# A change to a kernel

A Trainium2 kernel in Tile for eight cores. Each change is traced through the code before it is run; then its result is given, and at the end why.

## The inputs

From the reference program:

~~~python
kernel_name = 'mk_seq_postln_d1_jaxref_r8_44db34'
~~~

The reference program's inputs, by name, type and shape, before any split over the cores:

~~~text
L0_attn_hidden_states: bfloat16 [2, 1024, 512]
L0_attn_up_w: bfloat16 [128, 512]
L0_attn_gate_w: bfloat16 [128, 512]
L0_attn_local_point: bfloat16 [128]
L0_attn_local_approx_output: bfloat16 [512, 128]
L0_attn_fuse_weight: bfloat16 [512, 128, 6]
L0_attn_discount_factor: bfloat16 [6]
L0_attn_ffn_gate_w: bfloat16 [1248, 512]
L0_attn_ffn_up_w: bfloat16 [1248, 512]
L0_attn_ffn_down_w: bfloat16 [512, 1248]
L0_ffn_c1_w: bfloat16 [16, 512]
L0_ffn_c2_w: bfloat16 [1792, 16]
L0_ffn_w1: bfloat16 [1792, 512]
L0_ffn_w2t: bfloat16 [1792, 512]
~~~

## The kernel

This version passes the check below.

~~~python
import concourse.bass as bass
from concourse import mybir
from concourse.masks import make_identity
from concourse.replica_groups import get_dma_mask_from_physical, logical_to_physical_core_id
from concourse.libnrt import PhysicalAddress
BF = mybir.dt.bfloat16
F32 = mybir.dt.float32
ACT = mybir.ActivationFunctionType
OP = mybir.AluOpType
AX = mybir.AxisListType
def input_shard_spec():
    return {"L0_attn_hidden_states": (None, ("core_a", "core_b", "hbm"), None)}
def kernel(tc, ins, outs):
    nc = tc.nc
    out = outs[0]
    H, S, F, G, I = 512, 128, 1248, 6, 1792
    hs = ins["L0_attn_hidden_states"]
    gw, uw, lp = ins["L0_attn_gate_w"], ins["L0_attn_up_w"], ins["L0_attn_local_point"]
    lao, fuse, disc = ins["L0_attn_local_approx_output"], ins["L0_attn_fuse_weight"], ins["L0_attn_discount_factor"]
    fg, fu, fd = ins["L0_attn_ffn_gate_w"], ins["L0_attn_ffn_up_w"], ins["L0_attn_ffn_down_w"]
    c1, c2, w1, w2 = ins["L0_ffn_c1_w"], ins["L0_ffn_c2_w"], ins["L0_ffn_w1"], ins["L0_ffn_w2t"]
    with (
        tc.sbuf_pool(name="const", bufs=1) as cp,
        tc.sbuf_pool(name="work", bufs=3) as wp,
        tc.sbuf_pool(name="small", bufs=4) as sp,
        tc.psum_pool(name="acc", bufs=2) as accp,
        tc.psum_pool(name="mm", bufs=4) as mmp,
        tc.psum_pool(name="tp", bufs=2) as tpp,
    ):
        xT = cp.tile([128, 4, 256], BF, name="xT")
        gwT = cp.tile([128, 4, S], BF, name="gwT")
        uwT = cp.tile([128, 4, S], BF, name="uwT")
        laoT = cp.tile([128, 1, H], BF, name="laoT")
        fgT = cp.tile([128, 4, F], BF, name="fgT")
        fuT = cp.tile([128, 4, F], BF, name="fuT")
        fdT = cp.tile([128, 10, H], BF, name="fdT")
        c1T = cp.tile([128, 4, 16], BF, name="c1T")
        w1T = cp.tile([128, 4, I], BF, name="w1T")
        w2n = cp.tile([128, 14, H], BF, name="w2n")
        fun = cp.tile([128, 4, S, G], BF, name="fun")
        c2n = cp.tile([128, 14, 16], BF, name="c2n")
        lpb = cp.tile([128, 1], BF, name="lpb")
        dcb = cp.tile([128, G], BF, name="dcb")
        T = nc.sync.dma_start_transpose
        T(out=xT[:], in_=hs[:, :, :].rearrange("b t h -> (b t) h"))
        T(out=fgT[:, :, 0:256], in_=fg[0:256, :])
        T(out=fuT[:, :, 0:256], in_=fu[0:256, :])
        T(out=gwT[:], in_=gw[:, :])
        T(out=uwT[:], in_=uw[:, :])
        nc.gpsimd.dma_start(out=lpb[:], in_=lp.rearrange("(p o) -> p o", o=1))
        nc.gpsimd.dma_start(out=dcb[:], in_=disc[:].unsqueeze(0).to_broadcast([128, G]))
        for f0, f1 in ((256, 640), (640, 1248)):
            T(out=fgT[:, :, f0:f1], in_=fg[f0:f1, :])
            T(out=fuT[:, :, f0:f1], in_=fu[f0:f1, :])
        nc.scalar.dma_start(out=fun[:], in_=fuse.rearrange("(j p) s g -> p j s g", p=128))
        nc.scalar.dma_start(out=c2n[:], in_=c2.rearrange("(j p) r -> p j r", p=128))
        T(out=laoT[:], in_=lao[:, :])
        T(out=fdT[:, 0:9, :], in_=fd[:, 0:1152])
        T(out=fdT[:, 9:10, :], in_=fd[:, 1120:1248])
        T(out=c1T[:], in_=c1[:, :])
        w2v = w2.rearrange("(j p) d -> p j d", p=128)
        for i0, i1 in ((0, 512), (512, 1024), (1024, 1792)):
            T(out=w1T[:, :, i0:i1], in_=w1[i0:i1, :])
        nc.sync.dma_start(out=w2n[:, 0:8, :], in_=w2v[:, 0:8, :])
        nc.sync.dma_start(out=w2n[:, 8:14, :], in_=w2v[:, 8:14, :])
        ident = cp.tile([128, 128], BF, name="ident")
        make_identity(nc, ident[:])
        e6 = cp.tile([128, G], F32, name="e6")
        nc.scalar.activation(out=e6[:], in_=dcb[:], func=ACT.Exp, scale=-1.0)
        nh = cp.tile([128, 1], F32, name="nh")
        nc.vector.memset(nh[:], -0.5)
        lpf = cp.tile([128, 1], F32, name="lpf")
        nc.vector.tensor_copy(out=lpf[:], in_=lpb[:])
        c2x = cp.tile([128, 14, 48], BF, name="c2x")
        nc.gpsimd.memset(c2x[:], 0.0)
        nc.vector.tensor_copy(out=c2x[:, :, 0:16], in_=c2n[:])
        nc.vector.tensor_copy(out=c2x[:, :, 32:48], in_=c2n[:])
        c1x = cp.tile([128, 4, 48], BF, name="c1x")
        nc.gpsimd.memset(c1x[:], 0.0)
        nc.vector.tensor_copy(out=c1x[:, :, 0:16], in_=c1T[:])
        nc.vector.tensor_copy(out=c1x[:, :, 32:48], in_=c1T[:])
        wz = cp.tile([128, 512], BF, name="wz")
        nc.vector.memset(wz[:], 0.0)
        pw = mmp.tile([128, 512], F32, name="pw", tag="mm")
        for _ in range(11):
            nc.tensor.matmul(pw[:], lhsT=wz[:, 0:128], rhs=wz[:], start=True, stop=True)
        tm = cp.tile([128, 7, 256], BF, name="tm")
        def s_path():
            ps = mmp.tile([128, 2, 256], F32, name="ps", tag="mm")
            for k in range(4):
                nc.tensor.matmul(ps[:, 0, :], lhsT=gwT[:, k, :], rhs=xT[:, k, :], start=(k == 0), stop=(k == 3))
            for k in range(4):
                nc.tensor.matmul(ps[:, 1, :], lhsT=uwT[:, k, :], rhs=xT[:, k, :], start=(k == 0), stop=(k == 3))
            d = cp.tile([128, 256], F32, name="d")
            nc.vector.tensor_scalar(out=d[:], in0=ps[:, 0, :], scalar1=lpf[:], scalar2=None, op0=OP.subtract)
            nc.scalar.copy(out=tm[:, 6, :], in_=ps[:, 1, :])
            d2 = cp.tile([128, 256], F32, name="d2")
            nc.vector.tensor_tensor(out=d2[:], in0=d[:], in1=d[:], op=OP.mult)
            dk = cp.tile([128, 256], F32, name="dk")
            nc.vector.scalar_tensor_tensor(out=dk[:], in0=d2[:], scalar=6.25, in1=d[:], op0=OP.is_le, op1=OP.mult)
            prev = None
            for m in range(G):
                q = cp.tile([128, 256], F32, name=f"q{m}")
                if m == 0:
                    nc.vector.tensor_tensor(out=q[:], in0=ps[:, 1, :], in1=d[:], op=OP.mult)
                else:
                    nc.vector.tensor_tensor(out=q[:], in0=prev[:], in1=(dk if m == 4 else d)[:], op=OP.mult)
                nc.scalar.activation(out=tm[:, m, :], in_=q[:], func=ACT.Copy, scale=e6[:, m:m + 1])
                prev = q
        act = cp.tile([128, 10, 256], BF, name="act")
        for f in range(10):
            f0 = f * 128 if f < 9 else 1120
            pf = mmp.tile([128, 2, 256], F32, name="pf", tag="mm")
            for k in range(4):
                nc.tensor.matmul(pf[:, 0, :], lhsT=fgT[:, k, f0:f0 + 128], rhs=xT[:, k, :], start=(k == 0), stop=(k == 3))
            for k in range(4):
                nc.tensor.matmul(pf[:, 1, :], lhsT=fuT[:, k, f0:f0 + 128], rhs=xT[:, k, :], start=(k == 0), stop=(k == 3))
            sg = wp.tile([128, 256], F32, name="sg")
            nc.scalar.activation(out=sg[:], in_=pf[:, 0, :], func=ACT.Silu)
            nc.vector.tensor_tensor(out=act[:, f, :], in0=sg[:], in1=pf[:, 1, :], op=OP.mult)
            if f == 9:
                nc.vector.memset(act[0:32, f, :], 0.0)
            if f == 1:
                s_path()
        fuT6 = cp.tile([128, G, H], BF, name="fuT6")
        for g in range(G):
            pt = tpp.tile([128, 512], BF, name="pt", tag="tp")
            for j in range(4):
                nc.tensor.transpose(pt[:, j * 128:(j + 1) * 128], fun[:, j, :, g], ident[:])
            if g % 2:
                nc.vector.tensor_copy(out=fuT6[:, g, :], in_=pt[:])
            else:
                nc.scalar.copy(out=fuT6[:, g, :], in_=pt[:])
        c2T = cp.tile([48, I], BF, name="c2T")
        for c in range(4):
            n = 4 if c < 3 else 2
            pt = tpp.tile([128, 512], BF, name="pt", tag="tp")
            for j in range(n):
                nc.tensor.transpose(pt[0:48, j * 128:(j + 1) * 128], c2x[:, c * 4 + j, :], ident[:])
            nc.scalar.copy(out=c2T[:, c * 512:c * 512 + n * 128], in_=pt[0:48, 0:n * 128])
        accs = []
        for t in range(2):
            acc = accp.tile([128, 512], F32, name="acc", tag="acc")
            accs.append(acc)
            tok = slice(t * 128, (t + 1) * 128)
            nc.tensor.matmul(acc[:], lhsT=tm[:, 6, tok], rhs=laoT[:, 0, :], start=True, stop=False)
            for k in range(4):
                nc.tensor.matmul(acc[:, k * 128:(k + 1) * 128], lhsT=xT[:, k, tok], rhs=ident[:], start=False, stop=False)
            for m in range(G):
                nc.tensor.matmul(acc[:], lhsT=tm[:, m, tok], rhs=fuT6[:, m, :], start=False, stop=False)
            for f in range(10):
                nc.tensor.matmul(acc[:], lhsT=act[:, f, tok], rhs=fdT[:, f, :], start=False, stop=(f == 9))
        def layernorm(acc, dst):
            st = sp.tile([128, 6], F32, name="st")
            nc.vector.bn_stats(out=st[:], in_=acc[:])
            mv = sp.tile([128, 2], F32, name="mv")
            nc.vector.bn_aggr(out=mv[:], in_=st[:])
            rs = sp.tile([128, 1], F32, name="rs")
            ve = sp.tile([128, 1], F32, name="ve")
            nc.vector.tensor_scalar(out=ve[:], in0=mv[:, 1:2], scalar1=1e-5, scalar2=None, op0=OP.add)
            nc.gpsimd.tensor_tensor(out=rs[:], in0=ve[:], in1=nh[:], op=OP.pow)
            nc.vector.tensor_scalar(out=dst, in0=acc[:], scalar1=mv[:, 0:1], scalar2=rs[:], op0=OP.subtract, op1=OP.mult)
        ys = cp.tile([128, 2, H], BF, name="ys")
        zs, xlTs = [], []
        for t in range(2):
            xl = wp.tile([128, H], BF, name="xl")
            layernorm(accs[t], xl[:])
            pt = tpp.tile([128, 512], BF, name="pt", tag="tp")
            for k in range(4):
                nc.tensor.transpose(pt[:, k * 128:(k + 1) * 128], xl[:, k * 128:(k + 1) * 128], ident[:])
            xlT = wp.tile([128, 4, 128], BF, name="xlT")
            nc.scalar.copy(out=xlT[:], in_=pt[:])
            pz = mmp.tile([128, 512], F32, name="pz", tag="mm")
            for k in range(4):
                nc.tensor.matmul(pz[0:48, 0:128], lhsT=c1x[:, k, :], rhs=xlT[:, k, :], start=(k == 0), stop=(k == 3))
            z = wp.tile([48, 128], BF, name="z")
            nc.vector.tensor_copy(out=z[:], in_=pz[0:48, 0:128])
            nc.vector.tensor_tensor(out=z[32:48, :], in0=pz[32:48, 0:128], in1=z[32:48, :], op=OP.subtract)
            zs.append(z)
            xlTs.append(xlT)
        for t in range(2):
            z, xlT = zs[t], xlTs[t]
            acc = accp.tile([128, 512], F32, name="acc", tag="acc")
            hm = cp.tile([128, I], BF, name=f"hm{t}")
            if t == 0:
                hm0 = hm
            hmT = wp.tile([128, 14, 128], BF, name="hmT")
            for c in range(4):
                n = 512 if c < 3 else 256
                cs = slice(c * 512, c * 512 + n)
                pi = mmp.tile([128, 512], F32, name="pi", tag="mm")
                nc.tensor.matmul(pi[:, 0:n], lhsT=z[:], rhs=c2T[:, cs], start=True, stop=True)
                ph = mmp.tile([128, 512], F32, name="ph", tag="mm")
                for k in range(4):
                    nc.tensor.matmul(ph[:, 0:n], lhsT=xlT[:, k, :], rhs=w1T[:, k, cs], start=(k == 0), stop=(k == 3))
                bm = sp.tile([128, 16], F32, name="bm")
                piv = pi[:, 0:n].rearrange("p (b i) -> p b i", i=32)
                nc.vector.tensor_reduce(out=bm[:, 0:n // 32], in_=piv, axis=AX.X, op=OP.max)
                mk = wp.tile([128, 512], BF, name="mk")
                nc.vector.tensor_tensor(out=mk[:, 0:n].rearrange("p (b i) -> p b i", i=32), in0=piv,
                                        in1=bm[:, 0:n // 32].unsqueeze(2).to_broadcast([128, n // 32, 32]), op=OP.is_ge)
                hr = wp.tile([128, 512], BF, name="hr")
                nc.scalar.activation(out=hr[:, 0:n], in_=ph[:, 0:n], func=ACT.Relu)
                nc.vector.tensor_tensor(out=hm[:, cs], in0=hr[:, 0:n], in1=mk[:, 0:n], op=OP.mult)
                pt = tpp.tile([128, 512], BF, name="pt", tag="tp")
                for j in range(n // 128):
                    nc.tensor.transpose(pt[:, j * 128:(j + 1) * 128], hm[:, c * 512 + j * 128:c * 512 + (j + 1) * 128], ident[:])
                nc.scalar.copy(out=hmT[:, c * 4:c * 4 + n // 128, :].rearrange("p j t -> p (j t)"), in_=pt[:, 0:n])
                for j in range(n // 128):
                    jj = c * 4 + j
                    nc.tensor.matmul(acc[:], lhsT=hmT[:, jj, :], rhs=w2n[:, jj, :], start=(jj == 0), stop=(jj == 13))
                if c == 0:
                    for k in range(4):
                        nc.tensor.matmul(acc[:, k * 128:(k + 1) * 128], lhsT=xlT[:, k, :], rhs=ident[:], start=False, stop=False)
            layernorm(acc, ys[:, t, :])
        every = [cp.tile([128, 8, H], BF, name=f"every{t}") for t in range(2)]
        for t in range(2):
            nc.vector.tensor_copy(out=every[t][:, 0, 0:1], in_=hm0[:, 0:1])
        with tc.collective(replica_groups=[list(range(8))], shared_outs=[e[:] for e in every], sems=2) as cc:
            for t in range(2):
                ov = out[t, :, :].rearrange("(r p) d -> p r d", p=128)
                for arm in tc.SwitchCoreId([mybir.EngineType.Pool, mybir.EngineType.SP], n=128):
                    rank = arm.logical % 8
                    base = arm.logical - rank
                    dst = logical_to_physical_core_id(base)
                    masks = [get_dma_mask_from_physical(logical_to_physical_core_id(base + r), dst) for r in range(1, 8)]
                    if rank == 0:
                        nc.sync.dma_start(out=ov[:, 0, :], in_=ys[:, t, :])
                        if t == 0:
                            cc.wait_entry_barrier(synchronizes=[every[t][:]])
                        cc.wait_inc(cc.sems[t], sum(m.bit_count() for m in masks), acquire=[every[t][:]])
                        nc.sync.dma_start(out=ov[:, 1:8, :], in_=every[t][:, 1:8, :])
                    else:
                        pa = PhysicalAddress.from_phys(dst, node_id=arm.node_id_4)
                        assert pa.rid == arm.pa.rid
                        cc.remote_dma(every[t][:, rank, :], ys[:, t, :], remote_sem=cc.sems[t], pid=pa.pnc,
                                      routing_id=pa.rid, dma_engine_mask=masks[rank - 1])
~~~

## The check

Each version is built for the chip and then run in the instruction-level simulator with its race detector on. The run must end, and the outputs must be finite and agree with the reference within bounds. A version can fail by a data race, a semaphore race, a deadlock, NaN or inf, wrong values, a read of memory that it has not written, or a refusal by the build. The simulator fills memory that was never written with NaN and refuses most reads of bytes that still belong to an earlier tile. Tile gives a tile its slot at its first write; tiles of one tag take their slots in the order in which the code first writes them, while other ready work may be reordered; a deadlock over slots is found when the kernel is built.

## Change 1, to the kernel above

~~~diff
--- before.py
+++ after.py
@@ -8,12 +8,15 @@
 ACT = mybir.ActivationFunctionType
 OP = mybir.AluOpType
 AX = mybir.AxisListType
+ENG = mybir.EngineType
 def input_shard_spec():
     return {"L0_attn_hidden_states": (None, ("core_a", "core_b", "hbm"), None)}
 def kernel(tc, ins, outs):
     nc = tc.nc
     out = outs[0]
     H, S, F, G, I = 512, 128, 1248, 6, 1792
+    NB = 14
+    CH = NB * 32
     hs = ins["L0_attn_hidden_states"]
     gw, uw, lp = ins["L0_attn_gate_w"], ins["L0_attn_up_w"], ins["L0_attn_local_point"]
     lao, fuse, disc = ins["L0_attn_local_approx_output"], ins["L0_attn_fuse_weight"], ins["L0_attn_discount_factor"]
@@ -26,204 +29,227 @@
         tc.psum_pool(name="acc", bufs=2) as accp,
         tc.psum_pool(name="mm", bufs=4) as mmp,
         tc.psum_pool(name="tp", bufs=2) as tpp,
+        tc.manual_schedule(engines={ENG.PE, ENG.SP}),
     ):
-        xT = cp.tile([128, 4, 256], BF, name="xT")
-        gwT = cp.tile([128, 4, S], BF, name="gwT")
-        uwT = cp.tile([128, 4, S], BF, name="uwT")
-        laoT = cp.tile([128, 1, H], BF, name="laoT")
-        fgT = cp.tile([128, 4, F], BF, name="fgT")
-        fuT = cp.tile([128, 4, F], BF, name="fuT")
-        fdT = cp.tile([128, 10, H], BF, name="fdT")
-        c1T = cp.tile([128, 4, 16], BF, name="c1T")
-        w1T = cp.tile([128, 4, I], BF, name="w1T")
-        w2n = cp.tile([128, 14, H], BF, name="w2n")
-        fun = cp.tile([128, 4, S, G], BF, name="fun")
-        c2n = cp.tile([128, 14, 16], BF, name="c2n")
-        lpb = cp.tile([128, 1], BF, name="lpb")
-        dcb = cp.tile([128, G], BF, name="dcb")
+        def ct(shape, name, dt=BF):
+            return cp.tile(shape, dt, name=name)
+        xT = ct([128, 4, 256], "xT")
+        gwn, uwn = ct([128, H], "gwn"), ct([128, H], "uwn")
+        gwT, uwT = ct([128, 4, S], "gwT"), ct([128, 4, S], "uwT")
+        laon, laoT = ct([128, 4, S], "laon"), ct([128, H], "laoT")
+        fgT, fuT = ct([128, 4, F], "fgT"), ct([128, 4, F], "fuT")
+        fdT, fdn = ct([128, 10, H], "fdT"), ct([128, 4, 96], "fdn")
+        c1n, c1T = ct([16, H], "c1n"), ct([128, 4, 16], "c1T")
+        c2n, c2x, c2T = ct([32, 56 * 16], "c2n"), ct([32, 56, 32], "c2x"), ct([32, I], "c2T")
+        w1T, w2n = ct([128, 4, I], "w1T"), ct([128, 14, H], "w2n")
+        fun, fuT6 = ct([128, 4, S, G], "fun"), ct([128, G, H], "fuT6")
+        lpb, dcb = ct([128, 1], "lpb"), ct([128, G], "dcb")
+        ident, wz = ct([128, 128], "ident"), ct([128, 512], "wz")
         T = nc.sync.dma_start_transpose
+        nc.vector.memset(wz[:], 0.0)
         T(out=xT[:], in_=hs[:, :, :].rearrange("b t h -> (b t) h"))
-        T(out=fgT[:, :, 0:256], in_=fg[0:256, :])
-        T(out=fuT[:, :, 0:256], in_=fu[0:256, :])
-        T(out=gwT[:], in_=gw[:, :])
-        T(out=uwT[:], in_=uw[:, :])
+        nc.scalar.dma_start(out=gwn[:], in_=gw[:, :])
+        nc.scalar.dma_start(out=uwn[:], in_=uw[:, :])
         nc.gpsimd.dma_start(out=lpb[:], in_=lp.rearrange("(p o) -> p o", o=1))
         nc.gpsimd.dma_start(out=dcb[:], in_=disc[:].unsqueeze(0).to_broadcast([128, G]))
-        for f0, f1 in ((256, 640), (640, 1248)):
+        make_identity(nc, ident[:])
+        for f0, f1 in ((0, 256), (256, 768), (768, 1248)):
             T(out=fgT[:, :, f0:f1], in_=fg[f0:f1, :])
             T(out=fuT[:, :, f0:f1], in_=fu[f0:f1, :])
-        nc.scalar.dma_start(out=fun[:], in_=fuse.rearrange("(j p) s g -> p j s g", p=128))
-        nc.scalar.dma_start(out=c2n[:], in_=c2.rearrange("(j p) r -> p j r", p=128))
-        T(out=laoT[:], in_=lao[:, :])
+            if f0 == 256:
+                nc.sync.dma_start(out=fun[:], in_=fuse.rearrange("(j p) s g -> p j s g", p=128))
+        nc.sync.dma_start(out=laon[:], in_=lao.rearrange("(j p) s -> p j s", p=128))
+        nc.sync.dma_start(out=fdn[:], in_=fd[:, 1152:1248].rearrange("(j p) f -> p j f", p=128))
         T(out=fdT[:, 0:9, :], in_=fd[:, 0:1152])
-        T(out=fdT[:, 9:10, :], in_=fd[:, 1120:1248])
-        T(out=c1T[:], in_=c1[:, :])
+        nc.sync.dma_start(out=c1n[:], in_=c1[:, :])
+        nc.sync.dma_start(out=c2n[:], in_=c2.rearrange("(p j) r -> p (j r)", p=32))
         w2v = w2.rearrange("(j p) d -> p j d", p=128)
-        for i0, i1 in ((0, 512), (512, 1024), (1024, 1792)):
-            T(out=w1T[:, :, i0:i1], in_=w1[i0:i1, :])
+        T(out=w1T[:, :, 0:896], in_=w1[0:896, :])
+        T(out=w1T[:, :, 896:1792], in_=w1[896:1792, :])
         nc.sync.dma_start(out=w2n[:, 0:8, :], in_=w2v[:, 0:8, :])
         nc.sync.dma_start(out=w2n[:, 8:14, :], in_=w2v[:, 8:14, :])
-        ident = cp.tile([128, 128], BF, name="ident")
-        make_identity(nc, ident[:])
-        e6 = cp.tile([128, G], F32, name="e6")
-        nc.scalar.activation(out=e6[:], in_=dcb[:], func=ACT.Exp, scale=-1.0)
-        nh = cp.tile([128, 1], F32, name="nh")
-        nc.vector.memset(nh[:], -0.5)
-        lpf = cp.tile([128, 1], F32, name="lpf")
+        base, nd, e6 = ct([128, G], "base", F32), ct([128, G], "nd", F32), ct([128, G], "e6", F32)
+        nc.gpsimd.memset(base[:], 2.718281828459045)
+        nc.gpsimd.tensor_scalar(out=nd[:], in0=dcb[:], scalar1=-1.0, scalar2=None, op0=OP.mult)
+        nc.gpsimd.tensor_tensor(out=e6[:], in0=base[:], in1=nd[:], op=OP.pow)
+        lpf, eps = ct([128, 1], "lpf", F32), ct([128, 1], "eps", F32)
         nc.vector.tensor_copy(out=lpf[:], in_=lpb[:])
-        c2x = cp.tile([128, 14, 48], BF, name="c2x")
+        nc.vector.memset(eps[:], 1e-5)
         nc.gpsimd.memset(c2x[:], 0.0)
-        nc.vector.tensor_copy(out=c2x[:, :, 0:16], in_=c2n[:])
-        nc.vector.tensor_copy(out=c2x[:, :, 32:48], in_=c2n[:])
-        c1x = cp.tile([128, 4, 48], BF, name="c1x")
-        nc.gpsimd.memset(c1x[:], 0.0)
-        nc.vector.tensor_copy(out=c1x[:, :, 0:16], in_=c1T[:])
-        nc.vector.tensor_copy(out=c1x[:, :, 32:48], in_=c1T[:])
-        wz = cp.tile([128, 512], BF, name="wz")
-        nc.vector.memset(wz[:], 0.0)
-        pw = mmp.tile([128, 512], F32, name="pw", tag="mm")
-        for _ in range(11):
-            nc.tensor.matmul(pw[:], lhsT=wz[:, 0:128], rhs=wz[:], start=True, stop=True)
-        tm = cp.tile([128, 7, 256], BF, name="tm")
-        def s_path():
-            ps = mmp.tile([128, 2, 256], F32, name="ps", tag="mm")
-            for k in range(4):
-                nc.tensor.matmul(ps[:, 0, :], lhsT=gwT[:, k, :], rhs=xT[:, k, :], start=(k == 0), stop=(k == 3))
-            for k in range(4):
-                nc.tensor.matmul(ps[:, 1, :], lhsT=uwT[:, k, :], rhs=xT[:, k, :], start=(k == 0), stop=(k == 3))
-            d = cp.tile([128, 256], F32, name="d")
-            nc.vector.tensor_scalar(out=d[:], in0=ps[:, 0, :], scalar1=lpf[:], scalar2=None, op0=OP.subtract)
-            nc.scalar.copy(out=tm[:, 6, :], in_=ps[:, 1, :])
-            d2 = cp.tile([128, 256], F32, name="d2")
+        def mm(o, l, r, start=True, stop=True):
+            nc.tensor.matmul(o, lhsT=l, rhs=r, start=start, stop=stop)
+        def ptile():
+            return tpp.tile([128, 512], BF, name="pt", tag="tp")
+        def mtile(name):
+            return mmp.tile([128, 512], F32, name=name, tag="mm")
+        def transpose4(dst, src, np_, w, eng):
+            pt = ptile()
+            for j in range(4):
+                nc.tensor.transpose(pt[0:w, j * np_:(j + 1) * np_], src(j), ident[0:np_, 0:np_])
+            eng(out=dst, in_=pt[0:w, 0:4 * np_])
+        vcopy, acopy = nc.vector.tensor_copy, nc.scalar.copy
+        pw = mtile("pw")
+        for _ in range(7):
+            mm(pw[:], wz[:, 0:128], wz[:])
+        transpose4(gwT[:].rearrange("p j s -> p (j s)"), lambda j: gwn[:, j * 128:(j + 1) * 128], 128, 128, vcopy)
+        transpose4(uwT[:].rearrange("p j s -> p (j s)"), lambda j: uwn[:, j * 128:(j + 1) * 128], 128, 128, vcopy)
+        tm = ct([128, 7, 256], "tm")
+        ps = mmp.tile([128, 2, 256], F32, name="ps", tag="mm")
+        for i, w in enumerate((gwT, uwT)):
+            for k in range(4):
+                mm(ps[:, i, :], w[:, k, :], xT[:, k, :], k == 0, k == 3)
+        d, d2, dk = ct([128, 256], "d", F32), ct([128, 256], "d2", F32), ct([128, 256], "dk", F32)
+        nc.vector.tensor_scalar(out=d[:], in0=ps[:, 0, :], scalar1=lpf[:], scalar2=None, op0=OP.subtract)
+        prev = ct([128, 256], "q0", F32)
+        nc.vector.tensor_tensor(out=prev[:], in0=ps[:, 1, :], in1=d[:], op=OP.mult)
+        acopy(out=tm[:, 6, :], in_=ps[:, 1, :])
+        def powers():
+            q = prev
             nc.vector.tensor_tensor(out=d2[:], in0=d[:], in1=d[:], op=OP.mult)
-            dk = cp.tile([128, 256], F32, name="dk")
             nc.vector.scalar_tensor_tensor(out=dk[:], in0=d2[:], scalar=6.25, in1=d[:], op0=OP.is_le, op1=OP.mult)
-            prev = None
             for m in range(G):
-                q = cp.tile([128, 256], F32, name=f"q{m}")
-                if m == 0:
-                    nc.vector.tensor_tensor(out=q[:], in0=ps[:, 1, :], in1=d[:], op=OP.mult)
-                else:
-                    nc.vector.tensor_tensor(out=q[:], in0=prev[:], in1=(dk if m == 4 else d)[:], op=OP.mult)
+                if m:
+                    qn = ct([128, 256], f"q{m}", F32)
+                    nc.vector.tensor_tensor(out=qn[:], in0=q[:], in1=(dk if m == 4 else d)[:], op=OP.mult)
+                    q = qn
                 nc.scalar.activation(out=tm[:, m, :], in_=q[:], func=ACT.Copy, scale=e6[:, m:m + 1])
-                prev = q
-        act = cp.tile([128, 10, 256], BF, name="act")
-        for f in range(10):
-            f0 = f * 128 if f < 9 else 1120
+        act = ct([128, 10, 256], "act")
+        def ffn_up(f):
+            n = 128 if f < 9 else 96
             pf = mmp.tile([128, 2, 256], F32, name="pf", tag="mm")
-            for k in range(4):
-                nc.tensor.matmul(pf[:, 0, :], lhsT=fgT[:, k, f0:f0 + 128], rhs=xT[:, k, :], start=(k == 0), stop=(k == 3))
-            for k in range(4):
-                nc.tensor.matmul(pf[:, 1, :], lhsT=fuT[:, k, f0:f0 + 128], rhs=xT[:, k, :], start=(k == 0), stop=(k == 3))
+            for i, w in enumerate((fgT, fuT)):
+                for k in range(4):
+                    mm(pf[0:n, i, :], w[:, k, f * 128:f * 128 + n], xT[:, k, :], k == 0, k == 3)
             sg = wp.tile([128, 256], F32, name="sg")
-            nc.scalar.activation(out=sg[:], in_=pf[:, 0, :], func=ACT.Silu)
-            nc.vector.tensor_tensor(out=act[:, f, :], in0=sg[:], in1=pf[:, 1, :], op=OP.mult)
-            if f == 9:
-                nc.vector.memset(act[0:32, f, :], 0.0)
+            nc.scalar.activation(out=sg[0:n], in_=pf[0:n, 0, :], func=ACT.Silu)
+            nc.vector.tensor_tensor(out=act[0:n, f, :], in0=sg[0:n], in1=pf[0:n, 1, :], op=OP.mult)
+        def fuse_t(g):
+            transpose4(fuT6[:, g, :], lambda j: fun[:, j, :, g], 128, 128, acopy if g % 2 else vcopy)
+        for f in range(6):
+            ffn_up(f)
             if f == 1:
-                s_path()
-        fuT6 = cp.tile([128, G, H], BF, name="fuT6")
-        for g in range(G):
-            pt = tpp.tile([128, 512], BF, name="pt", tag="tp")
-            for j in range(4):
-                nc.tensor.transpose(pt[:, j * 128:(j + 1) * 128], fun[:, j, :, g], ident[:])
-            if g % 2:
-                nc.vector.tensor_copy(out=fuT6[:, g, :], in_=pt[:])
-            else:
-                nc.scalar.copy(out=fuT6[:, g, :], in_=pt[:])
-        c2T = cp.tile([48, I], BF, name="c2T")
+                powers()
+        for f in range(6, 10):
+            fuse_t(f - 6)
+            ffn_up(f)
+        fuse_t(4)
+        fuse_t(5)
+        transpose4(laoT[:], lambda j: laon[:, j, :], 128, 128, vcopy)
+        accs = [accp.tile([128, 512], F32, name="acc", tag="acc") for _ in range(2)]
+        def s_part(t):
+            acc, tok = accs[t], slice(t * 128, (t + 1) * 128)
+            mm(acc[:], tm[:, 6, tok], laoT[:], True, False)
+            for k in range(4):
+                mm(acc[:, k * 128:(k + 1) * 128], xT[:, k, tok], ident[:], False, False)
+            for m in range(G):
+                mm(acc[:], tm[:, m, tok], fuT6[:, m, :], False, False)
+        def down(t, f0, f1):
+            acc, tok = accs[t], slice(t * 128, (t + 1) * 128)
+            for f in range(f0, f1):
+                n = 128 if f < 9 else 96
+                mm(acc[:], act[0:n, f, tok], fdT[0:n, f, :], False, f == 9)
+        def layernorm(acc, dst):
+            st, mv = sp.tile([128, 6], F32, name="st"), sp.tile([128, 2], F32, name="mv")
+            nc.vector.bn_stats(out=st[:], in_=acc[:])
+            nc.vector.bn_aggr(out=mv[:], in_=st[:])
+            sd, rs = sp.tile([128, 1], F32, name="sd"), sp.tile([128, 1], F32, name="rs")
+            nc.scalar.activation(out=sd[:], in_=mv[:, 1:2], func=ACT.Sqrt, bias=eps[:])
+            nc.vector.reciprocal(out=rs[:], in_=sd[:])
+            nc.vector.tensor_scalar(out=dst, in0=acc[:], scalar1=mv[:, 0:1], scalar2=rs[:], op0=OP.subtract, op1=OP.mult)
+        xls = [ct([128, H], f"xl{t}") for t in range(2)]
+        xlTs = [ct([128, 4, 128], f"xlT{t}") for t in range(2)]
+        zs = [ct([16, 128], f"z{t}") for t in range(2)]
+        def xl_t(t):
+            transpose4(xlTs[t][:].rearrange("p k t -> p (k t)"), lambda k: xls[t][:, k * 128:(k + 1) * 128], 128, 128, acopy)
+        def zmm(t):
+            pz = mtile("pz")
+            for k in range(4):
+                mm(pz[0:16, 0:128], c1T[:, k, :], xlTs[t][:, k, :], k == 0, k == 3)
+            acopy(out=zs[t][:], in_=pz[0:16, 0:128])
+        hms = [ct([128, I], f"hm{t}") for t in range(2)]
+        hmTs = [ct([128, 14, 128], f"hmT{t}") for t in range(2)]
+        def up2(t, c):
+            z, xlT, hm = zs[t], xlTs[t], hms[t]
+            cs = slice(c * CH, (c + 1) * CH)
+            pi, ph = mtile("pi"), mtile("ph")
+            mm(pi[:, 0:CH], z[:], c2T[0:16, cs])
+            for k in range(4):
+                mm(ph[:, 0:CH], xlT[:, k, :], w1T[:, k, cs], k == 0, k == 3)
+            bm = sp.tile([128, NB], F32, name="bm")
+            piv = pi[:, 0:CH].rearrange("p (b i) -> p b i", i=32)
+            nc.vector.tensor_reduce(out=bm[:], in_=piv, axis=AX.X, op=OP.max)
+            mk, hr = wp.tile([128, CH], BF, name="mk"), wp.tile([128, CH], BF, name="hr")
+            nc.vector.tensor_tensor(out=mk[:].rearrange("p (b i) -> p b i", i=32), in0=piv,
+                                    in1=bm[:].unsqueeze(2).to_broadcast([128, NB, 32]), op=OP.is_ge)
+            nc.scalar.activation(out=hr[:], in_=ph[:, 0:CH], func=ACT.Relu)
+            nc.vector.tensor_tensor(out=hm[:, cs], in0=hr[:], in1=mk[:], op=OP.mult)
+        accs2 = []
+        def hm_t(t, j0, j1):
+            pt = ptile()
+            for j in range(j0, j1):
+                nc.tensor.transpose(pt[:, (j - j0) * 128:(j - j0 + 1) * 128], hms[t][:, j * 128:(j + 1) * 128], ident[:])
+            acopy(out=hmTs[t][:, j0:j1, :].rearrange("p j t -> p (j t)"), in_=pt[:, 0:(j1 - j0) * 128])
+        def down2(t, j0, j1):
+            acc = accs2[t]
+            for j in range(j0, j1):
+                mm(acc[:], hmTs[t][:, j, :], w2n[:, j, :], j == 0, j == 13)
+                if j == 0:
+                    for k in range(4):
+                        mm(acc[:, k * 128:(k + 1) * 128], xlTs[t][:, k, :], ident[:], False, False)
+        s_part(0)
+        down(0, 0, 10)
+        layernorm(accs[0], xls[0][:])
+        s_part(1)
+        transpose4(c1T[:].rearrange("p j r -> p (j r)"), lambda j: c1n[:, j * 128:(j + 1) * 128], 16, 128, vcopy)
+        nc.vector.tensor_copy(out=c2x[:, :, 0:16], in_=c2n[:].rearrange("p (j r) -> p j r", r=16))
+        nc.vector.transpose(out=c2T[:].rearrange("r (p j) -> r j p", p=32), in_=c2x[:])
+        down(1, 0, 5)
+        xl_t(0)
+        down(1, 5, 9)
+        zmm(0)
+        down(1, 9, 10)
+        layernorm(accs[1], xls[1][:])
         for c in range(4):
-            n = 4 if c < 3 else 2
-            pt = tpp.tile([128, 512], BF, name="pt", tag="tp")
-            for j in range(n):
-                nc.tensor.transpose(pt[0:48, j * 128:(j + 1) * 128], c2x[:, c * 4 + j, :], ident[:])
-            nc.scalar.copy(out=c2T[:, c * 512:c * 512 + n * 128], in_=pt[0:48, 0:n * 128])
-        accs = []
+            up2(0, c)
+            if c == 2:
+                xl_t(1)
+            if c == 3:
+                zmm(1)
+        accs2.append(accp.tile([128, 512], F32, name="acc2", tag="acc"))
+        for c in range(4):
+            up2(1, c)
+        SEG = ((0, 3), (3, 7), (7, 10), (10, 14))
+        hm_t(0, *SEG[0])
+        hm_t(0, *SEG[1])
+        down2(0, *SEG[0])
+        hm_t(0, *SEG[2])
+        down2(0, *SEG[1])
+        hm_t(0, *SEG[3])
+        down2(0, *SEG[2])
+        hm_t(1, *SEG[0])
+        down2(0, *SEG[3])
+        ys = ct([128, 2, H], "ys")
+        layernorm(accs2[0], ys[:, 0, :])
+        accs2.append(accp.tile([128, 512], F32, name="acc2", tag="acc"))
+        hm_t(1, *SEG[1])
+        down2(1, *SEG[0])
+        hm_t(1, *SEG[2])
+        down2(1, *SEG[1])
+        hm_t(1, *SEG[3])
+        down2(1, *SEG[2])
+        down2(1, *SEG[3])
+        layernorm(accs2[1], ys[:, 1, :])
+        every = [ct([128, 8, H], f"every{t}") for t in range(2)]
         for t in range(2):
-            acc = accp.tile([128, 512], F32, name="acc", tag="acc")
-            accs.append(acc)
-            tok = slice(t * 128, (t + 1) * 128)
-            nc.tensor.matmul(acc[:], lhsT=tm[:, 6, tok], rhs=laoT[:, 0, :], start=True, stop=False)
-            for k in range(4):
-                nc.tensor.matmul(acc[:, k * 128:(k + 1) * 128], lhsT=xT[:, k, tok], rhs=ident[:], start=False, stop=False)
-            for m in range(G):
-                nc.tensor.matmul(acc[:], lhsT=tm[:, m, tok], rhs=fuT6[:, m, :], start=False, stop=False)
-            for f in range(10):
-                nc.tensor.matmul(acc[:], lhsT=act[:, f, tok], rhs=fdT[:, f, :], start=False, stop=(f == 9))
-        def layernorm(acc, dst):
-            st = sp.tile([128, 6], F32, name="st")
-            nc.vector.bn_stats(out=st[:], in_=acc[:])
-            mv = sp.tile([128, 2], F32, name="mv")
-            nc.vector.bn_aggr(out=mv[:], in_=st[:])
-            rs = sp.tile([128, 1], F32, name="rs")
-            ve = sp.tile([128, 1], F32, name="ve")
-            nc.vector.tensor_scalar(out=ve[:], in0=mv[:, 1:2], scalar1=1e-5, scalar2=None, op0=OP.add)
-            nc.gpsimd.tensor_tensor(out=rs[:], in0=ve[:], in1=nh[:], op=OP.pow)
-            nc.vector.tensor_scalar(out=dst, in0=acc[:], scalar1=mv[:, 0:1], scalar2=rs[:], op0=OP.subtract, op1=OP.mult)
-        ys = cp.tile([128, 2, H], BF, name="ys")
-        zs, xlTs = [], []
-        for t in range(2):
-            xl = wp.tile([128, H], BF, name="xl")
-            layernorm(accs[t], xl[:])
-            pt = tpp.tile([128, 512], BF, name="pt", tag="tp")
-            for k in range(4):
-                nc.tensor.transpose(pt[:, k * 128:(k + 1) * 128], xl[:, k * 128:(k + 1) * 128], ident[:])
-            xlT = wp.tile([128, 4, 128], BF, name="xlT")
-            nc.scalar.copy(out=xlT[:], in_=pt[:])
-            pz = mmp.tile([128, 512], F32, name="pz", tag="mm")
-            for k in range(4):
-                nc.tensor.matmul(pz[0:48, 0:128], lhsT=c1x[:, k, :], rhs=xlT[:, k, :], start=(k == 0), stop=(k == 3))
-            z = wp.tile([48, 128], BF, name="z")
-            nc.vector.tensor_copy(out=z[:], in_=pz[0:48, 0:128])
-            nc.vector.tensor_tensor(out=z[32:48, :], in0=pz[32:48, 0:128], in1=z[32:48, :], op=OP.subtract)
-            zs.append(z)
-            xlTs.append(xlT)
-        for t in range(2):
-            z, xlT = zs[t], xlTs[t]
-            acc = accp.tile([128, 512], F32, name="acc", tag="acc")
-            hm = cp.tile([128, I], BF, name=f"hm{t}")
-            if t == 0:
-                hm0 = hm
-            hmT = wp.tile([128, 14, 128], BF, name="hmT")
-            for c in range(4):
-                n = 512 if c < 3 else 256
-                cs = slice(c * 512, c * 512 + n)
-                pi = mmp.tile([128, 512], F32, name="pi", tag="mm")
-                nc.tensor.matmul(pi[:, 0:n], lhsT=z[:], rhs=c2T[:, cs], start=True, stop=True)
-                ph = mmp.tile([128, 512], F32, name="ph", tag="mm")
-                for k in range(4):
-                    nc.tensor.matmul(ph[:, 0:n], lhsT=xlT[:, k, :], rhs=w1T[:, k, cs], start=(k == 0), stop=(k == 3))
-                bm = sp.tile([128, 16], F32, name="bm")
-                piv = pi[:, 0:n].rearrange("p (b i) -> p b i", i=32)
-                nc.vector.tensor_reduce(out=bm[:, 0:n // 32], in_=piv, axis=AX.X, op=OP.max)
-                mk = wp.tile([128, 512], BF, name="mk")
-                nc.vector.tensor_tensor(out=mk[:, 0:n].rearrange("p (b i) -> p b i", i=32), in0=piv,
-                                        in1=bm[:, 0:n // 32].unsqueeze(2).to_broadcast([128, n // 32, 32]), op=OP.is_ge)
-                hr = wp.tile([128, 512], BF, name="hr")
-                nc.scalar.activation(out=hr[:, 0:n], in_=ph[:, 0:n], func=ACT.Relu)
-                nc.vector.tensor_tensor(out=hm[:, cs], in0=hr[:, 0:n], in1=mk[:, 0:n], op=OP.mult)
-                pt = tpp.tile([128, 512], BF, name="pt", tag="tp")
-                for j in range(n // 128):
-                    nc.tensor.transpose(pt[:, j * 128:(j + 1) * 128], hm[:, c * 512 + j * 128:c * 512 + (j + 1) * 128], ident[:])
-                nc.scalar.copy(out=hmT[:, c * 4:c * 4 + n // 128, :].rearrange("p j t -> p (j t)"), in_=pt[:, 0:n])
-                for j in range(n // 128):
-                    jj = c * 4 + j
-                    nc.tensor.matmul(acc[:], lhsT=hmT[:, jj, :], rhs=w2n[:, jj, :], start=(jj == 0), stop=(jj == 13))
-                if c == 0:
-                    for k in range(4):
-                        nc.tensor.matmul(acc[:, k * 128:(k + 1) * 128], lhsT=xlT[:, k, :], rhs=ident[:], start=False, stop=False)
-            layernorm(acc, ys[:, t, :])
-        every = [cp.tile([128, 8, H], BF, name=f"every{t}") for t in range(2)]
-        for t in range(2):
-            nc.vector.tensor_copy(out=every[t][:, 0, 0:1], in_=hm0[:, 0:1])
+            nc.vector.tensor_copy(out=every[t][:, 0, 0:1], in_=hms[0][:, 0:1])
         with tc.collective(replica_groups=[list(range(8))], shared_outs=[e[:] for e in every], sems=2) as cc:
             for t in range(2):
                 ov = out[t, :, :].rearrange("(r p) d -> p r d", p=128)
-                for arm in tc.SwitchCoreId([mybir.EngineType.Pool, mybir.EngineType.SP], n=128):
+                for arm in tc.SwitchCoreId([ENG.Pool, ENG.SP], n=128):
                     rank = arm.logical % 8
-                    base = arm.logical - rank
-                    dst = logical_to_physical_core_id(base)
-                    masks = [get_dma_mask_from_physical(logical_to_physical_core_id(base + r), dst) for r in range(1, 8)]
+                    first = arm.logical - rank
+                    dst = logical_to_physical_core_id(first)
+                    masks = [get_dma_mask_from_physical(logical_to_physical_core_id(first + r), dst) for r in range(1, 8)]
                     if rank == 0:
                         nc.sync.dma_start(out=ov[:, 0, :], in_=ys[:, t, :])
                         if t == 0:
~~~

### Trace

**Step 1. Hunks, in order.**
- Imports and constants: adds `ENG`, `NB = 14`, `CH = NB * 32` = 448.
- Pools: adds `tc.manual_schedule(engines={ENG.PE, ENG.SP})`. PSUM pools stay acc 2, mm 4, tp 2.
- Tiles: new raw tiles `gwn`, `uwn`, `laon`, `fdn`, `c1n`. `c2n` becomes `[32, 56 * 16]`, `c2x` `[32, 56, 32]`, `c2T` `[32, I]`.
- Loads: `gw`, `uw`, `lao`, `c1` and the last 96 columns of `fd` become plain DMAs. `fdT[:, 9:10, :]` loses its transposing DMA.
- Constants: `e6` by `pow` on GpSimd, new `eps`, `nh` removed.
- Helpers `mm`, `ptile`, `mtile`, `transpose4`; 7 warm-up matmuls in place of 11.
- S path and up projection: chunk 9 shrinks to 96 rows, without the memset.
- `layernorm` uses Sqrt and reciprocal; `z` becomes `[16, 128]` without a residual part.
- Second FFN: four chunks of 448, transposes by `SEG`, reordered emission.
- Tail: `base` renamed `first`, `hm0` becomes `hms[0]`. The collective is otherwise as before.

**Step 2. PSUM and matmul width.** Each `pt` is 512 bf16, 1 KiB, padded to one bank; each `mm` or `acc` tile is 512 fp32, one bank. 2 + 4 + 2 = 8 banks, all there are. `pi[:, 0:CH]` spans 448 fp32 in one bank. Legal.

**Step 3. `gwT`, `uwT`.** `gwn` is `[128, 512]` with s on partitions. For j = 0, `transpose4` turns columns 0 to 127 into `pt[0:128, 0:128]`; j = 3 uses 384 to 511. The destination order `(j s)` gives h = j*128 + p, matching `xT[:, k, :]`. Both raw tiles are loaded on the ACT queue and `ident` is made before the first transpose is written. The layout holds.

**Step 4. `laoT`, `c1T`, `fuT6`.** `laon[:, j, :]` holds h = j*128 + p against s, and its transpose lands at columns j*128, so `laoT[s, h]` is right. For `c1n`, np_ = 16 and w = 128: `pt[0:128, j*16:(j+1)*16]` with `ident[0:16, 0:16]`; j = 3 ends at column 64, and `c1T` has 4*16 = 64. Every destination has an even run, which is what the Trainium skill's PSUM page asks of a 2-byte transpose. `fuse_t` runs g = 0 to 3 inside the loop, then 4 and 5, so all six slabs are written before `s_part(0)`.

**Step 5. `c2T`.** Row i of c2 is p*56 + j. `c2x[p, j, r]` is transposed as 56 blocks of 32 by 32 into `"r (p j) -> r j p"`, giving `c2T[r, p*56 + j]`, which is c2[i, r]. GpSimd zeroes the whole of `c2x` before the copy into 0:16, so columns 16 to 31 are defined. Only `c2T[0:16, cs]` is read. Correct.

**Step 6. Chunk 9 of the down projection.** Does every operand of f = 9 have a writer? `ffn_up(9)` has n = 96, reads weight columns 1152 to 1247 and writes `act[0:96, 9, :]`. Then `down` executes `mm(acc[:], act[0:n, f, tok], fdT[0:n, f, :], False, f == 9)`, reading `fdT[0:96, 9, :]`.

Writers of `fdT`: `T(out=fdT[:, 0:9, :], in_=fd[:, 0:1152])` covers indices 0 to 8. The old `T(out=fdT[:, 9:10, :], ...)` is deleted. In its place `fdn` is loaded from `fd[:, 1152:1248]`, which needs a transpose into slab 9.

**Step 7. Search for that transpose.** The `transpose4` destinations are `gwT`, `uwT`, `fuT6[:, g, :]`, `laoT`, `xlTs[t]` and `c1T`. The direct `nc.tensor.transpose` calls outside the helper write `pt` for `hmTs`. `fdn` occurs only in its declaration and its load; nothing reads it. No memset touches `fdT` either. Thus 96 partitions by 512 bf16 values of slab 9 are never written.

The tile is in the `const` pool with one slot and its own name, and slabs 0 to 8 give it that slot, so slab 9 is fresh memory and not leftovers of another tile.

**Step 8. When is it met?** `s_part(0)` opens the group with start=True, then `down(0, 0, 10)` runs f = 0, a middle f = 5 on full 128 rows with written slabs, and f = 9 on the unwritten slab. Every core takes this path; no condition skips it. With a NaN fill the product would make the whole of `accs[0]` NaN, then `xls[0]`, and later the output. The immediate event is the read of unwritten SBUF.

**Step 9. Could something stop the version sooner, in the build?** TensorE order: `pi` and `ph` take two of four `mm` slots per `up2`, and their readers on VectorE and ScalarE need nothing later from TensorE. `xl_t(1)` at c = 2 needs `layernorm(accs[1])`, written after `down(1, 9, 10)`, earlier in TensorE order. `acc` first writes run accs[0], accs[1], accs2[0], accs2[1]; the third waits for `layernorm(accs[0])`, whose inputs precede it, and the fourth for `layernorm(accs[1])`. No cycle appears. SP's loads precede its output DMAs and use single-slot tiles with no earlier occupant.

**Step 10. Operands and numbers.** GpSimd's new operations touch SBUF only. ACT reads `mv` and `eps` from SBUF. The GpSimd `pow` with base e yields exp(-disc). `z` loses its low-order residual, so some block maxima could flip; whether that exceeds the bound cannot be read from the page, and it comes after step 8.

`hm_t` covers j = 0–2, 3–6, 7–9, 10–13, all 14; 4*448 = 1792 columns of `hm` are written before any `hm_t`.

**Step 11. Weighing.** The certain fault is `fdT[0:96, 9, :]`, read by TensorE with no writer on any schedule. NaN in the accumulator is its consequence, and value drift from `z` is only possible and later. No build refusal or deadlock was found ahead of it. The version is expected to fail by a read of never-written memory; a report of the resulting NaN is the nearest alternative.

Verdict before the run: it reads memory that it has not written, or goes out of bounds (chance of passing: 3 in 100).

### Result

The version read memory that it had not written, or went out of bounds.

~~~text
concourse.bass_interp.WorkerFailure: Worker process crashed during simulation: 1 (exit code 1), 2 (exit code 1), 3 (exit code 1), 4 (exit code 1), 5 (exit code 1), 6 (exit code 1), 7 (exit code 1), 8 (exit code 1)
Worker 1 raised RuntimeError: Attempt to read data for sbuf tensor fdT_123 (id: 15) accessed memory that's uninitialized
(The other workers' errors are in this exception's `raised`, and on stderr.)
~~~

## Trying a fix

Steps 6 and 7 found this fault. The message names `fdT_123` as read uninitialized in sbuf, and slab 9 of `fdT` is the part without a writer: `fdn` is loaded and nothing reads it. The repair must supply its transpose into `fdT[0:96, 9, :]`.

~~~diff
--- before.py
+++ after.py
@@ -136,4 +136,5 @@
         fuse_t(5)
         transpose4(laoT[:], lambda j: laon[:, j, :], 128, 128, vcopy)
+        transpose4(fdT[0:96, 9, :], lambda j: fdn[:, j, :], 128, 96, vcopy)
         accs = [accp.tile([128, 512], F32, name="acc", tag="acc") for _ in range(2)]
         def s_part(t):
~~~

Four transposes of [128, 96] fill `pt[0:96, 0:512]`, and one copy writes exactly the 96 rows that f = 9 reads, with h = j*128 + p. The call precedes `down` in the TensorE order and takes a `tp` slot that a VectorE copy frees, so no cycle arises and no tile is added. The remaining risk is what the crash hid: block maxima flipped by the single bf16 `z`, or the order near the collective. Chance of passing: 80 in 100.

The patched version passed the check.

The run confirms that the added transposes supply the missing slab, and that the bf16 `z` without its residual and the order near the collective pass this check; the patched version was not run on a chip. The patch cures the fault: it adds the missing data movement, keeps the rest of the change and gives up no part of it. No other raw tile of the change lacks a reader. One phrase before the run was too strong: the call does add a tile, one more `pt` of tag `tp`, though no new slot.

## Why change 1 failed

The deciding rule comes from the code and the stated check: every byte that a matmul reads needs an earlier write. Before the change, `T(out=fdT[:, 9:10, :], in_=fd[:, 1120:1248])` protected this read. The message does not name the instruction, but in the code only `down` reads `fdT`.

A chip would be harmed as well: by the code the matmul would add products with whatever SBUF held there. That was not run.

The trace in hindsight. The forecast was right. Steps 6 and 7 decided it, and both hold: step 6 noticed that chunk 9 had lost its transposing DMA, and step 7 listed the `transpose4` destinations and found `fdn` loaded but unused.

Step 10 left open whether dropping the low-order half of `z` shifts values past the bound. The patched version keeps that `[16, 128]` form and passes, so the check's bounds hold with it. The slot order of step 9 also stands there, and it builds. Step 8's NaN was a prediction beyond the first event; the simulator stopped at the read.

To carry over. When a change replaces a direct transposing load by a plain load into a raw tile plus an on-chip transpose, check for each raw tile that some instruction reads it and writes the final slab, the odd-sized last chunk included.
